# A change to a kernel

A Trainium2 kernel in raw Bass. Each change is traced through the code before it is run; then its result is given, and at the end why.

## The inputs

From the reference program:

~~~python
kernel_name = 'mk_conv_attn_hybrid_d4_conv_nchw512_r4_017889'
~~~

The reference program's inputs, by name, type and shape:

~~~text
x: float32 [8, 128, 16, 16]
L0_conv_Wq: float32 [16, 128]
L0_conv_bq: float32 [16]
L0_conv_Wk: float32 [16, 128]
L0_conv_bk: float32 [16]
L0_conv_Wv: float32 [128, 128]
L0_conv_bv: float32 [128]
L0_conv_gamma: float32 [1]
L0_conv_Wf: float32 [128, 128]
L0_conv_bn_w: float32 [128]
L0_conv_bn_b: float32 [128]
L0_conv_bn_mean: float32 [128]
L0_conv_bn_var: float32 [128]
L1_conv_Wq: float32 [64, 128]
L1_conv_bq: float32 [64]
L1_conv_Wk: float32 [64, 128]
L1_conv_bk: float32 [64]
L1_conv_Wv: float32 [128, 128]
L1_conv_bv: float32 [128]
L1_conv_Ws: float32 [16, 128]
L1_conv_bs: float32 [16]
L1_conv_We: float32 [16, 128]
L1_conv_be: float32 [16]
L2_attn_Wq: float32 [128, 128]
L2_attn_bq: float32 [128]
L2_attn_Wk: float32 [128, 128]
L2_attn_bk: float32 [128]
L2_attn_Wv: float32 [128, 128]
L2_attn_bv: float32 [128]
L2_attn_Wo: float32 [128, 128]
L2_attn_bo: float32 [128]
L2_ffn_gate_w: float32 [128, 8]
L2_ffn_gate_b: float32 [8]
L2_ffn_w1: float32 [8, 128, 512]
L2_ffn_b1: float32 [8, 512]
L2_ffn_w2: float32 [8, 512, 128]
L2_ffn_b2: float32 [8, 128]
L3_attn_Wq: float32 [128, 128]
L3_attn_Wkv: float32 [128, 256]
L3_attn_Wo: float32 [128, 128]
L3_attn_bo: float32 [128]
L3_ffn_router_w: float32 [128, 8]
L3_ffn_w1: float32 [8, 128, 256]
L3_ffn_w2: float32 [8, 256, 128]
L3_ffn_w3: float32 [8, 128, 256]
~~~

## The kernel

This version passes the check below. Parts that the changes do not touch are left out, as marked.

~~~python
from contextlib import ExitStack
import numpy as np
import concourse.bass as bass
from concourse import mybir
F32 = mybir.dt.float32
F32R = mybir.dt.float32r
BF16 = mybir.dt.bfloat16
U32, I32 = mybir.dt.uint32, mybir.dt.int32
ALU = mybir.AluOpType
ACT = mybir.ActivationFunctionType
AX = mybir.AxisListType
P = 128
B = 8
N = 256
S = N // P
T = B * N
# ... lines 17 to 19 left out
E = 8
TOPK = 2
F2 = 512
F3 = 256
CH = 512
NCH = T // CH
BLK = B * P
# ... lines 27 to 34 stand in the diff
    ("Wqk0", 3 * KD), ("Wv0", P), ("Wf0", P), ("W1", 2 * QK1 + P + KD), ("We1", KD), ("ident", P),
    ("bv0", 1), ("bn_w", 1), ("bn_b", 1), ("bn_mean", 1), ("bn_var", 1), ("bq0", 1), ("bk0", 1), ("be1", 1),
    ("gamma", 1), ("bv2", 1), ("bias1", 2 * QK1 + P + KD),
# ... lines 38 to 44 stand in the diff
_at = 0
for _name, _w in PACK:
    AT[_name] = (_at, _at + _w)
    _at += _w
NPACK = _at
class Chain:
    def __init__(self, engine, sem):
        self.engine, self.sem, self.base, self.n, self.total = engine, sem, None, 0, 0
# ... lines 53 to 68 left out
def build(nc, a, out):
    ctx = ExitStack()
    with ctx:
        def sb(name, shape, dt=F32):
            return ctx.enter_context(nc.sbuf_tensor(name, shape, dt))
        def sem(name):
            return ctx.enter_context(nc.semaphore(name))
        ps = ctx.enter_context(nc.psum_tensor("ps", [P, 8, CH], F32))
# ... lines 77 to 79 left out
        def wc(name, lo=0, hi=None, rows=P):
            x, y = AT[name]
            return w[0:rows, x + lo:(y if hi is None else x + hi)]
        ident = wc("ident")
        identb = sb("identb", [P, P], BF16)
        t = sb("t", [P, S, B, P])
        halfs = sb("halfs", [P, B])
        ones = sb("ones", [1, P])
        onesb = sb("onesb", [3, P], BF16)
        bo3p, bo3s, bo3r = sb("bo3p", [3, 3, P], BF16), sb("bo3s", [3, P], BF16), sb("bo3r", [3, P])
        stats = sb("stats", [P, S, B, 6])
# ... lines 91 to 99 stand in the diff
        braw = nc.alloc_sbuf_tensor_at("braw", [2 * E, F2 + P], F32, offset=nc.sbuf_base - 4 * (F2 + P))[:]
        xc = sb("xc", [P, S, B, P])
        lnT = sb("lnT", [P, S, BLK])
        s_zero, s_tri, s_braw, s_bH = sem("zero_rows"), sem("tri_ready"), sem("biases_loaded"), sem("biases_high")
        s_raw2 = [sem("weights2_a"), sem("weights2_b")]
        s_h2, s_l2, s_raw3, s_h3, s_l3 = sem("weights2_h"), sem("weights2_l"), sem("weights3"), sem("weights3_h"), sem("weights3_l")
        wq3H, wq3L = sb("wq3H", [P, 2 * P], F32R), sb("wq3L", [P, 2 * P], F32R)
        wk3H, wk3L = sb("wk3H", [P, 2 * P], F32R), sb("wk3L", [P, 2 * P], F32R)
        wv3H, wv3L = sb("wv3H", [P, P], F32R), sb("wv3L", [P, P], F32R)
        wo3 = sb("wo3", [P, 3, P], BF16)
        wtmp = sb("wtmp", [P, P])
# ... lines 111 to 116 stand in the diff
        s_w, s_w2, s_id = sem("packed_loaded"), sem("rest_loaded"), sem("identb_ready")
        s_set_pe, s_set_v, s_set_p = sem("setup_pe"), sem("setup_dve"), sem("setup_pool")
        s_rot = sem("rotated_ready")
        dve_s, pool_s = sem("dve_steps"), sem("pool_steps")
        L = B // 2
        xs = own("xs", [P, L, CH])
# ... lines 123 to 133 left out
        still = own("still", [P, CH])
        s_still = sem("still")
# ... lines 136 to 150 left out
        def ln_moments(dve, ch, halves, images=range(B)):
# ... lines 152 to 178 left out
        def _(sp):
            early = AT["bias1"][1]
            sp.dma_start(w[:, 0:early], a["pack"][:, 0:early]).then_inc(s_w, 16)
            for p in range(L):
                sp.dma_start(xs[:, p, :].rearrange("c (b n) -> c b n", b=2),
                             a["x"][2 * p:2 * p + 2].rearrange("b c n -> c b n")).then_inc(m[f"xs{p}"], 16)
# ... lines 185 to 192 stand in the diff
            chp.engine = pool
            chp.done(pool.memset(halfs[:], -0.5))
            chp.done(pool.memset(ones[:], 1.0))
            pool.memset(still[:], 0.0).then_inc(s_still, 1)
# ... lines 197 to 203 left out
            pool.tensor_tensor(bn_s[:], wc("bn_w"), bn_inv[:], ALU.mult).then_inc(s_set_p, 1)
# ... lines 205 to 221 left out
            pool.sem_inc(s_rot, 1)
        @block.tensor
        def _(pe):
# ... lines 225 to 230 left out
            def keep_busy(bank, n):
                for _ in range(n):
                    pe.matmul(bank, ident, w[:, 0:CH], start=True, stop=True)
# ... lines 234 to 241 left out
            def energies(p):
# ... lines 243 to 248 left out
                x.then_inc(m["ep"], 1)
# ... lines 250 to 269 left out
            def projections1(half):
                def step(p):
# ... lines 272 to 274 left out
                    for c in range(2):
                        at = (2 * half + c) * P
# ... lines 277 to 311 left out
        def _(act):
            act.wait_ge(s_set_v, 3)
            act.preload_act_table(ACT.Exp)
            def queries_keys(p):
                act.wait_ge(m["qkp"], p + 1)
                act.activation(q0[:, p, :], bank(p, 0)[0:KD], ACT.Identity, bias=wc("bq0", rows=KD)).then_inc(m["qk0"], 1)
                act.activation(k0[:, p, :], bank(p, 0)[2 * KD:3 * KD], ACT.Identity, bias=wc("bk0", rows=3 * KD)[2 * KD:]).then_inc(m["qk0"], 1)
# ... lines 319 to 329 left out
            def keys1(p):
                act.wait_ge(m["kep"], p + 1)
                act.activation(ke1[:, p, :], bank(p, 0)[0:KD], ACT.Identity, bias=wc("be1", rows=KD)).then_inc(m["ke"], 1)
# ... lines 333 to 348 left out
        def _(dve):
# ... lines 350 to 353 left out
            dve.tensor_scalar(gM[:], ps[:, 0, 0:P], wc("gamma"), None, ALU.mult).then_inc(s_set_v, 1)
            dve.tensor_scalar(bn_t[:], ps[:, 0, P:P + 1], wc("gamma"), wc("bn_mean"), ALU.mult, ALU.subtract).then_inc(s_set_v, 1)
            dve.wait_ge(s_set_p, 1)
            dve.wait_ge(s_set_v, 2)
            dve.tensor_scalar(bn_t[:], bn_t[:], bn_s[:], wc("bn_b"), ALU.mult, ALU.add).then_inc(s_set_v, 1)
# ... lines 359 to 361 left out
            def maxima(p):
                dve.wait_ge(m["ep"], p + 1)
                dve.tensor_reduce(nm0[:, p, :], banks(p).rearrange("p a (i n) -> p (a i) n", i=2), AX.X, ALU.max,
                                  negate=True).then_inc(m["nm"], 1)
            def normalise(p):
# ... lines 367 to 369 left out
                dve.tensor_tensor(A0[:, p], A0[:, p], sm0[:, p, :, None].to_broadcast([P, 4, N]), ALU.mult).then_inc(m["an"], 1)
# ... lines 371 to 373 left out
            def projected1(half):
                def step(p):
                    dve.wait_ge(m["prp"], L * half + p + 1)
                    dve.tensor_tensor(pr1[:, p, 2 * half:2 * half + 2], banks(p)[:, :, 0:272],
                                      wc("bias1")[:, None].to_broadcast([P, 2, 272]), ALU.add).then_inc(m["pr"], 1)
                return step
            def gate_sums(p):
# ... lines 381 to 383 left out
                dve.tensor_reduce(g1[:, p, :], qk1[:, p], AX.X, ALU.add).then_inc(m["z"], 1)
            def gate(p):
# ... lines 386 to 390 left out
                dve.tensor_tensor(vd1[:, p], pr1[:, p, :, 2 * QK1:2 * QK1 + P], g1[:, p, :, None].to_broadcast([P, 4, P]), ALU.mult).then_inc(m["vd"], 1)
# ... lines 392 to 395 left out
            def normalise1(p):
# ... lines 397 to 399 left out
                dve.tensor_tensor(a1[:, p], a1[:, p], sm1[:, p, :, None].to_broadcast([P, 2, KD]), ALU.mult).then_inc(m["a1"], 1)
# ... lines 401 to 422 left out
        ln = {n: sem("ln_" + n) for n in "var rst nrm".split()}
        def ln_variance(dve, ch, s):
            ch.wait()
            dve.tensor_scalar(var[:, s, :], mv[:, s, :, 1], LN_EPS, None, ALU.add).then_inc(ln["var"], 1)
        def ln_pool(pool, n, s):
            pool.wait_ge(ln["var"], S * n + s + 1)
            pool.tensor_tensor(rstd[:, s, :], var[:, s, :], halfs[:], ALU.pow).then_inc(ln["rst"], 1)
        def ln_apply(dve, n, s):
            dve.wait_ge(ln["rst"], S * n + s + 1)
# ... lines 432 to 439 left out
        def keep_busy(pe, bank, n):
            for _ in range(n):
                pe.matmul(ps[:, bank, :], ident, w[:, 0:CH], start=True, stop=True)
        def flat(banks):
            return banks.rearrange("p a b -> p (a b)")
        def ln_transposes(pe, n, done, s, bank=0, each=B):
# ... lines 446 to 508 left out
        def _(act):
            act.preload_act_table(ACT.Exp)
            def normalised(s, g):
                act.wait_ge(m2["ltp"], 2 * s + g + 1)
                act.activation(lnT[:, s, g * CH:(g + 1) * CH], ps[:, LB2 + 2 * s + g, :], ACT.Copy).then_inc(m2["lt"], 1)
# ... lines 514 to 520 left out
            def exponentials(s):
                act.wait_ge(m2["ep"], s + 1)
                act.activation(sc2[:, s], sc2[:, s], ACT.Exp).then_inc(m2["e"], 1)
            def sums(s):
                for g in range(2):
                    act.wait_ge(m2["pred"], B * s + 4 * (g + 1))
                    act.activation(oT2[:, s, g * CH:(g + 1) * CH], ps[:, OTB2 + g, :], ACT.Identity, bias=wc("bv2")).then_inc(m2["ot"], 1)
# ... lines 528 to 534 left out
            act.activation(trib[:], wc("tri"), ACT.Copy).then_inc(s_tri, 1)
# ... lines 536 to 546 left out
            act.activation(lnT[:, 0, :], flat(ps[:, 2:4, :]), ACT.Copy).then_inc(gs["lt"], 1)
        @block2.tensor
        def _(pe):
# ... lines 550 to 587 left out
            pe.wait_ge(m2["lt"], 2)
# ... lines 589 to 592 left out
            pe.wait_ge(m2["lt"], 4)
# ... lines 594 to 613 left out
        def _(dve):
# ... lines 615 to 643 left out
            def centre(s):
                dve.wait_ge(m2["red"], B * (s + 1))
                sc = sc2[:, s]
                chv.done(dve.tensor_reduce(mx2[:, s], sc.rearrange("p q k h -> p q h k"), AX.X, ALU.max))
                chv.wait()
                dve.tensor_tensor(sc, sc, mx2[:, s][:, :, None].to_broadcast([P, B, B, H]), ALU.subtract).then_inc(m2["ep"], 1)
            def normalise(s):
# ... lines 651 to 655 left out
                dve.tensor_tensor(sc2[:, s], sc2[:, s], mx2[:, s][:, :, None].to_broadcast([P, B, B, H]), ALU.mult).then_inc(m2["pn"], 1)
# ... lines 657 to 690 left out
        c3 = {n: sem("chunk3_" + n) for n in "var rst nrm tp xh xl".split()}
        c4 = {n: sem("chunk4_" + n) for n in "var rst nrm tp".split()}
# ... lines 693 to 700 left out
        def pair_apply(dve, c, cs=c3):
# ... lines 702 to 705 left out
            k.then_inc(cs["nrm"], 1)
        def pair_bank(c, cs):
            return ps[:, c if cs is c4 else 6 + c % 2, :]
        def pair_transposes(pe, c, cs=c3):
            pe.wait_ge(cs["nrm"], c + 1)
# ... lines 711 to 713 left out
        def pair_high(act, c, cs=c3):
            act.wait_ge(cs["tp"], c + 1)
            act.activation(xH[:, c * CH:(c + 1) * CH], pair_bank(c, cs), ACT.Copy).then_inc(cs["xh"], 1)
        def pair_low(dve, c, cs=c3):
            dve.wait_ge(cs["xh"], c + 1)
            cols = slice(c * CH, (c + 1) * CH)
            dve.tensor_tensor(xL[:, cols], pair_bank(c, cs), xH[:, cols].bitcast(F32), ALU.subtract).then_inc(cs["xl"], 1)
        def pair_columns(c):
# ... lines 722 to 735 stand in the diff
                        x = dve.scalar_tensor_tensor(t[:, s, b, :], y_rows(k, s, b), gk[:, row(layer, s, b), k:k + 1],
                                                     t[:, s, b, :], ALU.mult, ALU.add)
                chv.done(x)
                chv.wait()
        def row(layer, s, b):
# ... lines 741 to 748 stand in the diff
        gathered = [sem(f"ex_gathered{c}") for c in range(NCH)]
        def experts(layer, wHL, n_up, hid, gate_w, gate_b):
            hc = hid // P
            up_cols = n_up * hid
            room.close()
            R, GR = S * B, S * B // 2
            lg = own(f"lg_{layer}", [P, R, E])
            pg = own(f"pg_{layer}", [P, R, E])
            rk = own(f"rk_{layer}", [P, R, E])
            sel = own(f"sel_{layer}", [P, R, TOPK, E])
            gmx = own(f"gmx_{layer}", [P, R])
            cmp = own(f"cmp_{layer}", [P, R, E, E])
# ... lines 761 to 771 stand in the diff
            hraw = own(f"hraw_{layer}", [P, 2, hid])
            hH = hidden[:, 0, 0:2 * hid].rearrange("p (a n) -> p a n", a=2)
            hL = hidden[:, 1, 0:2 * hid].rearrange("p (a n) -> p a n", a=2)
            yo = own(f"yo_{layer}", [P, NYO, P])
            outT = own(f"outT_{layer}", [P, NCH, CH]) if layer == 1 else None
            z0 = {n: layer * counted for n, counted in FIRST.items()}
            ld0 = [layer * 16 * len(range(n, NT, NXG)) for n in range(NXG)]
            st0 = [layer * 16 * len(range(n, NT, NYO)) for n in range(NYO)]
# ... lines 780 to 812 stand in the diff
                        sp.dma_start(out.rearrange("b c n -> c b n")[:, 2 * c:2 * c + 2, :],
                                     outT[:, c, :].rearrange("c (b n) -> c b n", b=2)).then_inc(z["fst"], 16)
                    sp.wait_ge(z["fst"], z0["fst"] + 16 * NCH)
            @blk.gpsimd
            def _(pool):
                chp.engine = pool
                if layer == 0:
                    ln_pool(pool, nn, 1)
                else:
# ... lines 822 to 836 stand in the diff
                        pool.tensor_tensor(wl[:], wc(name), wh[:].bitcast(F32), ALU.subtract).then_inc(w3["l"], 1)
                    pool.wait_ge(w3["h"], 4)
                    pool.tensor_tensor(wtmp[:], wc("Wo3"), wo3[:, 0], ALU.subtract).then_inc(w3["r"], 1)
                    pool.wait_ge(w3["r"], 1)
                    pool.wait_ge(w3["h"], 5)
                    pool.tensor_tensor(wo3[:, 2], wtmp[:], wo3[:, 1], ALU.subtract).then_inc(w3["o"], 1)
# ... lines 843 to 848 left out
                    chp.done(pool.tensor_tensor(bo3p[:, 2], bo3r[:], bo3p[:, 1], ALU.subtract))
                    chp.wait()
                    for i in range(3):
                        chp.done(pool.tensor_scalar(bo3p[:, i], bo3p[:, i], wc("ident", i, i + 1, rows=3), None, ALU.mult))
                    chp.wait()
                    chp.done(pool.tensor_tensor(bo3s[:], bo3p[:, 0], bo3p[:, 1], ALU.add))
# ... lines 855 to 868 stand in the diff
                    act.preload_act_table(ACT.Exp)
                    for name, wh in (("Wq3", wq3H[:]), ("Wk3", wk3H[:]), ("Wv3", wv3H[:]), ("Wo3", wo3[:, 0])):
                        act.activation(wh, wc(name), ACT.Copy).then_inc(w3["h"], 1)
                    for g in range(2):
                        act.wait_ge(gs["ltp"], 2 + g)
                        act.activation(lnT[:, 1, g * CH:(g + 1) * CH], ps[:, 2 + g, :], ACT.Copy).then_inc(z["lt"], 1)
                else:
                    for c in range(NCH):
                        act.wait_ge(c4["tp"], c + 1)
                        act.activation(pair_columns(c), pair_bank(c, c4), ACT.Copy).then_inc(z["lt"], 1)
                for g in range(2):
                    act.wait_ge(z["ep"], z0["ep"] + g + 1)
                    act.activation(pg[:, GR * g:GR * (g + 1), :], lg[:, GR * g:GR * (g + 1), :], ACT.Exp).then_inc(z["e"], 1)
# ... lines 882 to 885 left out
                def high(j):
                    act.wait_ge(z["xt"], z0["xt"] + j + 1)
                    if j >= NX:
                        act.wait_ge(z["up"], z0["up"] + j - NX + 1)
                    act.activation(xa[:, j % NX, :], ps[:, XB + j % 2, 0:P], ACT.Copy).then_inc(z["xh"], 1)
                def activated(j):
                    act.wait_ge(z["up"], z0["up"] + j + 1)
                    if j >= 2:
                        act.wait_ge(z["ht"], z0["ht"] + j - 1)
                    act.activation(hraw[:, j % 2, :], ps[:, HB + j % 2, 0:hid], ACT.Gelu if layer == 0 else ACT.Silu).then_inc(z["act"], 1)
                def hidden_high(j):
                    act.wait_ge(z["ht"], z0["ht"] + j + 1)
                    if j >= 2:
                        act.wait_ge(z["yp"], z0["yp"] + j - 1)
                    act.activation(hH[:, j % 2, :], ps[:, HTB + j % 2, 0:hid], ACT.Copy).then_inc(z["hH"], 1)
# ... lines 901 to 909 left out
                if layer == 1:
                    for c in range(NCH):
                        act.wait_ge(z["ftp"], z0["ftp"] + c + 1)
                        act.activation(outT[:, c, :], ps[:, c, :], ACT.Copy).then_inc(z["fo"], 1)
            @blk.tensor
            def _(pe):
                def logits(r, columns):
                    return pe.matmul(ps[:, LGB[r // GR], r * E:(r + 1) * E], columns, wc(gate_w), start=True, stop=True)
                if layer == 0:
                    for s in range(S):
                        for b in range(B):
                            if s == 0:
                                pe.wait_ge(gs["lt"], 1)
                            elif b % 4 == 0:
                                pe.wait_ge(z["lt"], z0["lt"] + 1 + b // 4)
                            x = logits(row(0, s, b), lnT[:, s, b * P:(b + 1) * P])
                        x.then_inc(z["lgp"], 1)
                        if s == 0:
                            ln_transposes(pe, nn, gs["ltp"], 1, 0, 4)
                else:
                    for c in range(NCH):
                        pair_transposes(pe, c, c4)
                    for c in range(NCH):
                        pe.wait_ge(z["lt"], z0["lt"] + c + 1)
                        for i in range(4):
                            x = logits(row(1, i % 2, 2 * c + i // 2), pair_columns(c)[:, i * P:(i + 1) * P])
                        if c % 2 == 1:
                            x.then_inc(z["lgp"], 1)
                def ranks(g):
                    pe.wait_ge(z["mask"], z0["mask"] + g + 1)
                    lo, end = GR * g, GR * (g + 1) + g
                    o = ps[:, RKB[g], 0:(R + 1) * E].rearrange("p (r e) -> p r e", e=E)
                    pe.matmul(o[:, lo:end], trib[:], maskb[:, lo:end, :], start=True, stop=False)
                    for r in range(end - 1):
                        n = end - max(r + 1, lo)
                        x = pe.matmul(o[:, end - n:end], onesPb[:], maskb[:, r:r + 1, :].to_broadcast([P, n, E]), start=False, stop=r == end - 2)
                    x.then_inc(z["rank"], 1)
# ... lines 947 to 952 stand in the diff
                    pe.wait_ge(z["oh"], z0["oh"] + 1)
                def tile_expert(j):
                    return pe.value_load(ej[0:1, j:j + 1], min_val=0, max_val=E - 1)
                def transposed(j):
                    pe.wait_ge(ld[j % NXG], ld0[j % NXG] + 16 * (j // NXG + 1))
                    if j >= 2:
                        pe.wait_ge(z["xl"], z0["xl"] + j - 1)
                    pe.transpose(ps[:, XB + j % 2, 0:P], xg[:, j % NXG, :], ident).then_inc(z["xt"], 1)
                def up(j):
                    e = tile_expert(j)
                    pe.wait_ge(z["xl"], z0["xl"] + j + 1)
                    if j >= 2:
                        pe.wait_ge(z["act"] if layer == 0 else z["hm"], j - 1)
# ... lines 966 to 971 left out
                    pe.matmul(o, xa[:, j % NX, :], wl, start=False, stop=True).then_inc(z["up"], 1)
                def hidden_transposed(j):
                    pe.wait_ge(z["act"] if layer == 0 else z["hm"], j + 1)
                    if j >= 2:
                        pe.wait_ge(z["hL"], z0["hL"] + j - 1)
                    for h in range(hc):
                        x = pe.transpose(ps[:, HTB + j % 2, h * P:(h + 1) * P], hraw[:, j % 2, h * P:(h + 1) * P], ident)
                    x.then_inc(z["ht"], 1)
                def down(j):
                    e = tile_expert(j)
                    pe.wait_ge(z["hL"], z0["hL"] + j + 1)
                    if j >= 2:
                        pe.wait_ge(z["yo"], z0["yo"] + j - 1)
# ... lines 985 to 993 left out
                    x.then_inc(z["yp"], 1)
# ... lines 995 to 1005 left out
                if layer == 1:
                    for c in range(NCH):
                        pe.wait_ge(z["fin"], z0["fin"] + c + 1)
                        for i in range(4):
                            x = pe.transpose(ps[:, c, i * P:(i + 1) * P], t[:, i % 2, 2 * c + i // 2, :], ident)
                        x.then_inc(z["ftp"], 1)
            @blk.vector
            def _(dve):
                chv.engine = dve
                def chained(x):
                    chv.done(x)
                    chv.wait()
                def centred(g):
                    rows = slice(GR * g, GR * (g + 1))
                    dve.wait_ge(z["lgp"], z0["lgp"] + g + 1)
# ... lines 1021 to 1026 left out
                    dve.tensor_tensor(lg[:, rows], lg[:, rows], gmx[:, rows, None].to_broadcast([P, GR, E]), ALU.subtract).then_inc(z["ep"], 1)
                def masked(g):
                    rows = slice(GR * g, GR * (g + 1))
                    dve.wait_ge(z["e"], z0["e"] + g + 1)
# ... lines 1031 to 1033 left out
                    if g == 0:
                        dve.wait_ge(z["clear"], z0["clear"] + 1)
                    for i in range(E):
                        def expert_i(n):
                            return pg[:, rows, i:i + 1].to_broadcast([P, GR, n])
                        if i > 0:
                            x = dve.tensor_tensor(cmp[:, rows, i, 0:i], pg[:, rows, 0:i], expert_i(i), ALU.is_ge)
                        if i + 1 < E:
                            x = dve.tensor_tensor(cmp[:, rows, i, i + 1:E], pg[:, rows, i + 1:E], expert_i(E - 1 - i), ALU.is_gt)
# ... lines 1043 to 1091 stand in the diff
                        chained(dve.tensor_tensor(gk[:], gk[:], gmx[:, :, None].to_broadcast([P, R, TOPK]), ALU.mult))
                if layer == 0:
                    ln_apply(dve, nn, 1)
                else:
                    ln_moments(dve, chv, range(S), (6, 7))
                    pair_variance(dve, chv, 3, c4)
                    for c in range(1, NCH):
                        pair_apply(dve, c, c4)
# ... lines 1100 to 1109 stand in the diff
                    dve.tensor_tensor(xb[:, j % NX, :], ps[:, XB + j % 2, 0:P], xa[:, j % NX, :].bitcast(F32),
                                      ALU.subtract).then_inc(z["xl"], 1)
                def multiplied(j):
                    dve.wait_ge(z["act"], z0["act"] + j + 1)
                    dve.tensor_tensor(hraw[:, j % 2, :], hraw[:, j % 2, :], ps[:, HB + j % 2, hid:2 * hid], ALU.mult).then_inc(z["hm"], 1)
                def hidden_low(j):
                    dve.wait_ge(z["hH"], z0["hH"] + j + 1)
                    dve.tensor_tensor(hL[:, j % 2, :], ps[:, HTB + j % 2, 0:hid], hH[:, j % 2, :].bitcast(F32), ALU.subtract).then_inc(z["hL"], 1)
                def result(j):
                    dve.wait_ge(z["yp"], z0["yp"] + j + 1)
                    if j >= NYO:
                        dve.wait_ge(st[j % NYO], st0[j % NYO] + 16 * (j // NYO))
                    o = ps[:, YB + j % 2, 0:2 * P]
                    dve.tensor_reduce(yo[:, j % NYO, :], o.rearrange("p (i n) -> p n i", i=2), AX.X, ALU.add).then_inc(z["yo"], 1)
                low(0)
                low(1)
                for p in range(NT + 2):
# ... lines 1127 to 1130 left out
                    if p >= 2:
                        result(p - 2)
                    if p + 2 < NT:
                        low(p + 2)
                    if layer == 0 and 3 <= p < 3 + E:
# ... lines 1136 to 1141 stand in the diff
                        dve.sem_inc(z["fin"], 1)
        room.close()
        wHL3 = ctx.enter_context(nc.sbuf_tensor("wHL3", [P, E, 2, 3 * F3], F32R, side="right"))
        wraw3 = nc.alloc_sbuf_tensor_at("wraw3", [P, E, 2, 3 * F3], F32, offset=nc.sbuf_top)
        experts(0, wHL2, 1, F2, "gate2", "gateb2")
# ... lines 1147 to 1167 left out
        def images(engine, step, around=None):
# ... lines 1169 to 1182 left out
        def fragment(b, g, n):
            return b + (g + n) // 4, (g + n) % 4 // 2, (g + n) % 2
        def ahead(b, g, n):
            return (b, g + n) if g + n < 4 else (b + 1, g + n - 4)
        def by_head(x):
# ... lines 1188 to 1199 stand in the diff
                if b >= 2:
                    pool.wait_ge(m3["v"], b - 1)
                if b % 2 == 0:
                    pool.wait_ge(m3["vf"], max(b // 2, 1))
# ... lines 1204 to 1206 left out
                pool.tensor_tensor(r, v, vp3[:, b, :, :, 0, :], ALU.subtract).then_inc(m3["vr"], 1)
# ... lines 1208 to 1210 left out
                pool.tensor_tensor(vp3[:, b, :, :, 2, :], r, vp3[:, b, :, :, 1, :], ALU.subtract).then_inc(m3["v"], 1)
            split_values(0)
            for b in range(1, B):
                pool.wait_ge(m3["sb"], 4 * b + 1)
# ... lines 1215 to 1218 left out
        def _(act):
# ... lines 1220 to 1224 left out
            def rounded(b, g):
                i = 4 * b + g
                act.wait_ge(m3["sp"], i + 1)
                if not (isinstance(b, int) and i < 2):
                    act.wait_ge(m3["ex"], 4 * (i - 1))
                act.activation(s3[:, g % 2], ps[:, SB + 2 * (g % 2):SB + 2 * (g % 2) + 2, :].rearrange("p a (s n) -> p (a s) n", s=2), ACT.Copy).then_inc(m3["sb"], 1)
# ... lines 1231 to 1273 left out
        def _(pe):
# ... lines 1275 to 1286 left out
            def scores(b, g):
# ... lines 1288 to 1290 left out
                if not (isinstance(b, int) and i < 2):
                    pe.wait_ge(m3["sb"], i - 1)
# ... lines 1293 to 1298 left out
                x.then_inc(m3["sp"], 1)
# ... lines 1300 to 1340 left out
            pe.wait_ge(c3["xl"], 1)
            for n in range(4):
                project(*fragment(0, 0, n), bank=n)
            def project_values(c):
                pe.wait_ge(c3["xl"], c + 1)
# ... lines 1346 to 1385 left out
        def _(dve):
# ... lines 1387 to 1395 left out
            def centre(b, g):
                dve.wait_ge(m3["sb"], 4 * b + g + 1)
# ... lines 1398 to 1401 left out
                for r in range(4):
                    dve.tensor_scalar(s3[:, g % 2, r, :], s3[:, g % 2, r, :], mx3[:, g, r:r + 1], None, ALU.subtract).then_inc(m3["sub"], 1)
            def normalise(b, g):
# ... lines 1405 to 1407 left out
                for r in range(4):
                    dve.tensor_scalar(p3[:, g % 2, r, :], p3[:, g % 2, r, :], sm3[:, g, r:r + 1], None, ALU.mult).then_inc(m3["p"], 1)
# ... lines 1410 to 1414 left out
            def gather(b, half):
                dve.wait_ge(m3["op"], 4 * b + 2 * half + 2)
                if half == 0 and (not isinstance(b, int) or b > 0):
                    dve.wait_ge(m3["otp"], b)
                with nc.allow_low_precision(reason="the reference's output here is bfloat16; the sum itself is float32"):
                    dve.tensor_reduce(by_head(o3b[:])[:, :, 4 * half:4 * half + 4, :],
                                      ps[:, OB, 0:384].rearrange("p (s h a d) -> p s h d a", s=S, h=4, a=3),
                                      AX.X, ALU.add).then_inc(m3["o"], 1)
# ... lines 1423 to 1435 left out
            def summed(c):
# ... lines 1437 to 1488 left out
def _layout(inp):
    def rows(v):
        return np.tile(np.asarray(v).reshape(1, -1), (P, 1))
# ... lines 1492 to 1497 left out
    def slots(x):
        return np.repeat(x.reshape(P, H, 1, DH), 2, axis=2).reshape(P, 2 * H * DH)
# ... lines 1500 to 1504 left out
    parts = {
# ... lines 1506 to 1512 left out
        "bn_mean": col(inp["L0_conv_bn_mean"]), "bn_var": col(inp["L0_conv_bn_var"]),
        "bq0": col(inp["L0_conv_bq"]), "bk0": np.concatenate([np.zeros((2 * KD, 1)), col(inp["L0_conv_bk"])[:P - 2 * KD]]), "be1": col(inp["L1_conv_be"]),
        "gamma": rows(inp["L0_conv_gamma"]), "bv2": col(inp["L2_attn_bv"]),
        "kmask": np.where(np.arange(P) % (2 * DH) < DH, 0.0, -1.0)[:, None],
# ... lines 1517 to 1524 stand in the diff
    pack = np.concatenate([np.asarray(parts[n], np.float32) for n, _ in PACK], 1)
    def down(x, hid):
        return x.reshape(E, hid // P, P, P).transpose(0, 2, 1, 3).reshape(E, P, hid)
    ex2 = np.concatenate([inp["L2_ffn_w1"], down(inp["L2_ffn_w2"], F2)], 2)
    b12 = np.tile(np.concatenate([inp["L2_ffn_b1"], inp["L2_ffn_b2"]], 1), (2, 1))
# ... lines 1530 to 1541 left out
~~~

## The check

Each version is built for the chip and then run in the instruction-level simulator with its race detector on. The run must end, and the outputs must be finite and agree with the reference within bounds. A version can fail by a data race, a semaphore race, a deadlock, NaN or inf, wrong values, a read of memory that it has not written, or a refusal by the build. The simulator fills memory that was never written with NaN and refuses most reads of bytes that still belong to an earlier tile.

## Change 1, to the kernel above

~~~diff
--- before.py
+++ after.py
@@ -27,8 +27,7 @@
 TM = P
 NT = (TOPK * T + E * (TM - 1)) // TM
 TROWS = E * T // TM
-ROWS = (TROWS + E) * TM
-NXG, NX, NYO = 8, 4, 3
+NXG, NX, NYO = 6, 4, 3
 BN_EPS = 1e-5
 LN_EPS = 1e-5
 PACK = [
@@ -38,7 +37,7 @@
     ("Wqkv2", 3 * P), ("Wqk2r", 2 * P), ("Wo2", P), ("gate2", E),
     ("Wq3", 2 * P), ("Wk3", 2 * P), ("Wv3", P), ("Wo3", P), ("router3", E), ("kmask", 1),
     ("bqk2", 2 * P), ("bqk2r", 2 * P), ("bo2", P), ("gateb2", E),
-    ("tri", P), ("steps", TROWS // E), ("upto", E * E), ("tiles", NT), ("regions", E), ("expert", 1), ("lowrow", 1),
+    ("tri", P), ("upto", E * E), ("iota", P), ("place", 1), ("expert", 1), ("lowrow", 1),
     ("bo3", P), ("cosq", B * DH), ("sinq", B * DH), ("cosk", B * DH), ("sink", B * DH),
     ]
 AT = {}
@@ -91,9 +90,8 @@
         mv = sb("mv", [P, S, B, 2])
         var = sb("var", [P, S, B])
         rstd = sb("rstd", [P, S, B])
-        xs_d = nc.dram_tensor("slots_in", [ROWS, P], F32, kind="Internal").ap()
-        ys_d = nc.dram_tensor("slots_out", [NT * TM, P], F32, kind="Internal").ap()
-        idx, idy = sb("idx", [P, S * B, TOPK], U32), sb("idy", [P, S * B, TOPK], U32)
+        xs_d = nc.dram_tensor("rows_in", [1 + TOPK * T, P], F32, kind="Internal").ap()
+        ys_d = nc.dram_tensor("rows_out", [1 + TOPK * T + NT * TM, P], F32, kind="Internal").ap()
         gk = sb("gk", [P, S * B, TOPK])
         trib, onesPb = sb("trib", [P, P], BF16), sb("onesPb", [P, P], BF16)
         bH, biases = sb("bH", [2 * E, F2 + P], F32R), sb("biases", [2 * E, F2 + P], F32R)
@@ -111,6 +109,10 @@
         wb2 = sb("wb2", [P, B, 2 * P])
         bb2 = sb("bb2", [P, B, 2 * P])
         hidden = nc.alloc_sbuf_tensor_at("hidden", [P, 2, B * 2 * P], F32R, offset=nc.sbuf_base - 2 * 4 * B * 2 * P)
+        lanes = nc.alloc_sbuf_tensor_at("lanes", [P, S * B * TOPK, P], BF16, offset=nc.sbuf_base - 2 * 4 * B * 2 * P)
+        rowno = nc.alloc_sbuf_tensor_at("rowno", [P, S * B * TOPK, 2, NT], BF16, offset=nc.sbuf_base - 4 * B * 2 * P)
+        hits = nc.alloc_sbuf_tensor_at("hits", [P, S * B * TOPK, NT], BF16,
+                                       offset=nc.sbuf_base - 4 * B * 2 * P + 2 * S * B * TOPK * 2 * NT)
         room = ExitStack()
         def own(name, shape, dt=F32):
             return room.enter_context(nc.sbuf_tensor(name, shape, dt))
@@ -185,8 +187,7 @@
             sp.dma_start(w[:, early:], a["pack"][:, early:]).then_inc(s_w2, 16)
             sp.dma_start(braw, a["b12"]).then_inc(s_braw, 16)
             sp.wait_ge(s_still, 1)
-            sp.dma_start(xs_d.rearrange("(p a q) c -> p a (q c)", p=P, q=CH // P),
-                         still[:, None, :].to_broadcast([P, ROWS // P // (CH // P), CH])).then_inc(s_zero, 16)
+            sp.dma_start(xs_d[0:1], still[0:1, 0:P]).then_inc(s_zero, 16)
             sp.wait_ge(s_zero, 16)
         @block.gpsimd
         def _(pool):
@@ -722,14 +723,17 @@
             return lnT[:].rearrange("p s n -> p (s n)")[:, c * CH:(c + 1) * CH]
         def y_rows(k, s, b):
             return xc[:, s, b, :] if k == 0 else lnT[:, s, b * P:(b + 1) * P]
-        def gather(pool, layer, c):
-            for b in (2 * c, 2 * c + 1):
-                for s in range(S):
-                    for k in range(TOPK):
-                        pool.indirect_dma_start(y_rows(k, s, b), None, ys_d[:],
-                                                bass.IndirectOffsetOnAxis(idy[:, row(layer, s, b), k:k + 1], 0)).then_inc(gathered[c], 16)
+        def by_place(dram, layer, k, s, images):
+            d = dram[1 + k * T:1 + (k + 1) * T]
+            return d.rearrange("(s b p) c -> s p b c" if layer == 0 else "(b s p) c -> s p b c", s=S, b=B)[s][:, images]
+        def fetch(sp, layer, c):
+            images = slice(2 * c, 2 * c + 2)
+            for s in range(S):
+                sp.dma_start(xc[:, s, images, :], by_place(ys_d, layer, 0, s, images)).then_inc(gathered[c], 16)
+                sp.dma_start(lnT[:, s, 2 * c * P:(2 * c + 2) * P].rearrange("p (b c) -> p b c", b=2),
+                             by_place(ys_d, layer, 1, s, images)).then_inc(gathered[c], 16)
         def combine(dve, layer, c):
-            dve.wait_ge(gathered[c], (layer + 1) * 16 * 2 * S * TOPK)
+            dve.wait_ge(gathered[c], (layer + 1) * 16 * S * TOPK)
             for k in range(TOPK):
                 for b in (2 * c, 2 * c + 1):
                     for s in range(S):
@@ -741,8 +745,9 @@
             return s * B + b if layer == 0 else b * S + s
         def place(layer, r):
             return (r // B, r % B) if layer == 0 else (r % S, r // S)
-        FIRST = dict(lt=2, lgp=2, ep=2, e=2, mask=2, rank=2, idx=2, clear=1, tab=1, sc=16 * TOPK * S * B, xt=NT, xh=NT, xl=NT, up=NT,
-                     act=NT, hm=0, ht=NT, hH=NT, hL=NT, yp=NT, yo=NT, stored=1, fin=0, ftp=0, fo=0, fst=0, oh=0)
+        CHK = 4
+        FIRST = dict(lt=2, lgp=2, ep=2, e=2, mask=2, rank=2, one=CHK, map=1, idx=1, idy=1, clear=1, tab=1, xst=16 * S * TOPK, xt=NT, xh=NT, xl=NT, up=NT,
+                     act=NT, hm=0, ht=NT, hH=NT, hL=NT, yp=NT, yo=NT, fin=0, ftp=0, fo=0, fst=0, oh=0)
         z = {n: sem("ex_" + n) for n in FIRST}
         ld = [sem(f"ex_ld{n}") for n in range(NXG)]
         st = [sem(f"ex_st{n}") for n in range(NYO)]
@@ -761,11 +766,16 @@
             maskb = own(f"maskb_{layer}", [P, R + 1, E], BF16)
             counts = own(f"counts_{layer}", [P, E])
             many = own(f"many_{layer}", [P, E, TROWS // E])
-            ntile, ctile, spare = own(f"ntile_{layer}", [P, E]), own(f"ctile_{layer}", [P, E]), own(f"spare_{layer}", [P, E])
+            ntile, ctile, begin = own(f"ntile_{layer}", [P, E]), own(f"ctile_{layer}", [P, E]), own(f"begin_{layer}", [P, E])
             upto = own(f"upto_{layer}", [P, E, E])
-            past, skip = own(f"past_{layer}", [P, NT, E]), own(f"skip_{layer}", [P, NT, E])
-            ejf, rtf = own(f"ejf_{layer}", [P, NT]), own(f"rtf_{layer}", [P, NT])
-            ej, rt = own(f"ej_{layer}", [P, NT], I32), own(f"rt_{layer}", [P, NT], I32)
+            past = own(f"past_{layer}", [P, NT, E])
+            ejf = own(f"ejf_{layer}", [P, NT])
+            ej = own(f"ej_{layer}", [P, NT], I32)
+            idx, idy = own(f"idx_{layer}", [P, NT], U32), own(f"idy_{layer}", [P, NT], U32)
+            idf, aside = own(f"idf_{layer}", [P, NT]), own(f"aside_{layer}", [P, NT])
+            pos = own(f"pos_{layer}", [P, TOPK, R], I32)
+            parts = own(f"parts_{layer}", [P, 2, R * TOPK], I32)
+            tile_of, lane_of = own(f"tile_of_{layer}", [P, R * TOPK]), own(f"lane_of_{layer}", [P, R * TOPK])
             oh = own(f"oh_{layer}", [2 * E, NT], F32R)
             xg = own(f"xg_{layer}", [P, NXG, P])
             xa, xb = own(f"xa_{layer}", [P, NX, P], F32R), own(f"xb_{layer}", [P, NX, P], F32R)
@@ -780,33 +790,25 @@
             nn = 1 + layer
             XB, HB, HTB, YB = 0, 2, 4, 6
             LGB, RKB = (6, 4), (7, 5)
+            MB, FILL, FILL1, FILL2 = 1, 3, 16, 14
             blk = room.enter_context(nc.Block())
-            def slot_rows(dram, at):
-                return dram.rearrange("(n p) c -> n p c", p=TM)[bass.ds(at, 1)].rearrange("a p c -> p (a c)")
             @blk.sync
             def _(sp):
                 if layer == 0:
                     sp.dma_start(wraw3[:, :, 1, :], a["ex3"].rearrange("e p n -> p e n")).then_inc(s_raw3, 16)
-                def tile_row(j):
-                    return sp.value_load(rt[0:1, j:j + 1], min_val=0, max_val=ROWS // TM - 1)
-                def load(j):
-                    if j >= NXG:
-                        sp.wait_ge(z["xt"], z0["xt"] + j - NXG + 1)
-                    sp.dma_start(xg[:, j % NXG, :], slot_rows(xs_d, tile_row(j))).then_inc(ld[j % NXG], 16)
-                def store(j):
-                    sp.wait_ge(z["yo"], z0["yo"] + j + 1)
-                    sp.dma_start(ys_d[j * TM:(j + 1) * TM], yo[:, j % NYO, :]).then_inc(st[j % NYO], 16)
-                sp.wait_ge(z["tab"], z0["tab"] + 1)
-                sp.wait_ge(z["sc"], z0["sc"] + 16 * TOPK * R)
-                for j in range(NXG):
-                    load(j)
-                for j in range(NT):
-                    store(j)
-                    if j + NXG < NT:
-                        load(j + NXG)
+                    for s in range(S):
+                        sp.wait_ge(ln["nrm"], S * nn + s + 1)
+                        for k in range(TOPK):
+                            sp.dma_start(by_place(xs_d, layer, k, s, slice(0, B)), xc[:, s]).then_inc(z["xst"], 16)
+                else:
+                    sp.wait_ge(c4["nrm"], NCH)
+                    for s in range(S):
+                        for k in range(TOPK):
+                            sp.dma_start(by_place(xs_d, layer, k, s, slice(0, B)), xc[:, s]).then_inc(z["xst"], 16)
                 for n in range(NYO):
                     sp.wait_ge(st[n], st0[n] + 16 * len(range(n, NT, NYO)))
-                sp.sem_inc(z["stored"], 1)
+                for c in range(NCH):
+                    fetch(sp, layer, c)
                 if layer == 1:
                     for c in range(NCH):
                         sp.wait_ge(z["fo"], z0["fo"] + c + 1)
@@ -822,15 +824,6 @@
                     pair_pool(pool, 3, c4)
                 pool.memset(cmp[:], 0.0)
                 pool.memset(maskb[:, R:R + 1, :], 0.0).then_inc(z["clear"], 1)
-                for g in range(2):
-                    pool.wait_ge(z["idx"], z0["idx"] + g + 1)
-                    if layer == 0 and g == 0:
-                        pool.wait_ge(s_zero, 16)
-                    for r in range(GR * g, GR * (g + 1)):
-                        s, b = place(layer, r)
-                        for k in range(TOPK):
-                            pool.indirect_dma_start(xs_d[0:E * T], bass.IndirectOffsetOnAxis(idx[:, r, k:k + 1], 0),
-                                                    xc[:, s, b, :], None).then_inc(z["sc"], 16)
                 if layer == 0:
                     for i, (name, wh, wl) in enumerate((("Wq3", wq3H, wq3L), ("Wk3", wk3H, wk3L), ("Wv3", wv3H, wv3L))):
                         pool.wait_ge(w3["h"], i + 1)
@@ -855,14 +848,26 @@
                     chp.wait()
                     chp.done(pool.tensor_tensor(bo3s[:], bo3s[:], bo3p[:, 2], ALU.add))
                     chp.wait()
-                    for e in range(E):
-                        pool.wait_ge(s_h3, e + 1)
-                        pool.tensor_tensor(wHL3[:, e, 1, :], wraw3[:, e, 1, :], wHL3[:, e, 0, :].bitcast(F32),
-                                           ALU.subtract).then_inc(s_l3, 1)
-                else:
-                    pool.wait_ge(z["stored"], z0["stored"] + 1)
-                    for c in range(NCH):
-                        gather(pool, layer, c)
+                def gather(j):
+                    if j >= NXG:
+                        pool.wait_ge(z["xt"], z0["xt"] + j - NXG + 1)
+                    pool.indirect_dma_start(xg[:, j % NXG, :], None, xs_d[:],
+                                            bass.IndirectOffsetOnAxis(idx[:, j:j + 1], 0)).then_inc(ld[j % NXG], 16)
+                def scatter(j):
+                    pool.wait_ge(z["yo"], z0["yo"] + j + 1)
+                    pool.indirect_dma_start(ys_d[:], bass.IndirectOffsetOnAxis(idy[:, j:j + 1], 0),
+                                            yo[:, j % NYO, :], None).then_inc(st[j % NYO], 16)
+                if layer == 0:
+                    pool.wait_ge(s_zero, 16)
+                pool.wait_ge(z["xst"], z0["xst"] + 16 * S * TOPK)
+                pool.wait_ge(z["idx"], z0["idx"] + 1)
+                for j in range(NXG):
+                    gather(j)
+                pool.wait_ge(z["idy"], z0["idy"] + 1)
+                for j in range(NT):
+                    scatter(j)
+                    if j + NXG < NT:
+                        gather(j + NXG)
             @blk.scalar
             def _(act):
                 if layer == 0:
@@ -947,6 +952,14 @@
                 pe.wait_ge(s_tri, 1)
                 for g in range(2):
                     ranks(g)
+                keep_busy(pe, FILL, FILL1)
+                for q in range(CHK):
+                    pe.wait_ge(z["one"], z0["one"] + q + 1)
+                    for i in range(q * R * TOPK // CHK, (q + 1) * R * TOPK // CHK):
+                        x = pe.matmul(ps[:, MB, 0:2 * NT], lanes[:, i, :], rowno[:, i].rearrange("p a n -> p (a n)"),
+                                      start=i == 0, stop=i == R * TOPK - 1)
+                x.then_inc(z["map"], 1)
+                keep_busy(pe, FILL, FILL2)
                 pe.wait_ge(s_l2 if layer == 0 else s_l3, E)
                 pe.wait_ge(z["tab"], z0["tab"] + 1)
                 if layer == 0:
@@ -1043,49 +1056,65 @@
                     chained(x)
                     chained(dve.tensor_reduce(rk[:, rows], cmp[:, rows], AX.X, ALU.add))
                     dve.tensor_scalar(maskb[:, rows], rk[:, rows], TOPK - 0.5, None, ALU.is_lt).then_inc(z["mask"], 1)
-                def slots(g):
-                    rows = slice(GR * g, GR * (g + 1))
-                    dve.wait_ge(z["rank"], z0["rank"] + g + 1)
-                    rankb = ps[:, RKB[g], 0:R * E].rearrange("p (r e) -> p r e", r=R)[:, rows]
-                    chained(dve.tensor_tensor(lg[:, rows], rankb, wc("regions")[:, None].to_broadcast([P, GR, E]), ALU.add))
-                    for k in range(TOPK):
-                        x = dve.scalar_tensor_tensor(sel[:, rows, k, :], rk[:, rows], float(k), lg[:, rows], ALU.is_equal, ALU.mult)
-                    chained(x)
-                    with nc.allow_low_precision(reason="a row's number: one whole number and zeros, summed in float32"):
-                        dve.tensor_reduce(idx[:, rows], sel[:, rows], AX.X, ALU.add).then_inc(z["idx"], 1)
-                def tables():
-                    chained(dve.tensor_copy(counts[:], ps[:, RKB[1], R * E:(R + 1) * E]))
+                def starts():
+                    dve.wait_ge(z["rank"], z0["rank"] + 2)
+                    chained(dve.tensor_scalar(counts[:], ps[:, RKB[1], R * E:(R + 1) * E], 1.0 / TM, None, ALU.mult))
                     chained(dve.tensor_tensor(many[:], counts[:, :, None].to_broadcast([P, E, TROWS // E]),
-                                              wc("steps")[:, None].to_broadcast([P, E, TROWS // E]), ALU.is_gt))
+                                              wc("iota", 0, TROWS // E)[:, None].to_broadcast([P, E, TROWS // E]), ALU.is_gt))
                     chained(dve.tensor_reduce(ntile[:], many[:], AX.X, ALU.add))
-                    dve.tensor_scalar(spare[:], ntile[:], -1.0, float(TROWS // E), ALU.mult, ALU.add)
                     chained(dve.tensor_tensor(upto[:], ntile[:, None].to_broadcast([P, E, E]), wc("upto").rearrange("p (i e) -> p i e", i=E), ALU.mult))
                     chained(dve.tensor_reduce(ctile[:], upto[:], AX.X, ALU.add))
-                    chained(dve.tensor_tensor(past[:], ctile[:, None].to_broadcast([P, NT, E]), wc("tiles")[:, :, None].to_broadcast([P, NT, E]), ALU.is_le))
-                    dve.tensor_reduce(ejf[:], past[:], AX.X, ALU.add)
-                    chained(dve.tensor_tensor(skip[:], past[:], spare[:, None].to_broadcast([P, NT, E]), ALU.mult))
-                    chained(dve.tensor_reduce(rtf[:], skip[:], AX.X, ALU.add))
-                    dve.tensor_tensor(rt[:], rtf[:], wc("tiles"), ALU.add)
+                    chained(dve.tensor_tensor(begin[:], ctile[:], ntile[:], ALU.subtract))
+                def slots():
+                    for g in range(2):
+                        rows = slice(GR * g, GR * (g + 1))
+                        rankb = ps[:, RKB[g], 0:R * E].rearrange("p (r e) -> p r e", r=R)[:, rows]
+                        x = dve.scalar_tensor_tensor(lg[:, rows], begin[:, None].to_broadcast([P, GR, E]), float(TM), rankb, ALU.mult, ALU.add)
+                    chained(x)
+                    for k in range(TOPK):
+                        x = dve.scalar_tensor_tensor(sel[:, :, k, :], rk[:], float(k), lg[:], ALU.is_equal, ALU.mult)
+                    chained(x)
+                    with nc.allow_low_precision(reason="a slot's number: one whole number and zeros, summed in float32"):
+                        chained(dve.tensor_reduce(pos[:].rearrange("p k r -> p r k"), sel[:], AX.X, ALU.add))
+                    flatpos = pos[:].rearrange("p k r -> p (k r)")
+                    dve.tensor_scalar(parts[:, 0], flatpos, 7, None, ALU.logical_shift_right)
+                    chained(dve.tensor_scalar(parts[:, 1], flatpos, TM - 1, None, ALU.bitwise_and))
+                    dve.tensor_copy(tile_of[:], parts[:, 0])
+                    chained(dve.tensor_copy(lane_of[:], parts[:, 1]))
+                    RK = R * TOPK
+                    chained(dve.tensor_tensor(hits[:], tile_of[:, :, None].to_broadcast([P, RK, NT]),
+                                              wc("iota", 0, NT)[:, None].to_broadcast([P, RK, NT]), ALU.is_equal))
+                    dve.tensor_scalar(rowno[:, :, 0], hits[:], wc("place"), None, ALU.mult)
+                    dve.scalar_tensor_tensor(rowno[:, :, 1], wc("iota", 0, RK)[:, :, None].to_broadcast([P, RK, NT]), float(P), hits[:], ALU.mult, ALU.mult)
+                    for q in range(CHK):
+                        some = slice(q * RK // CHK, (q + 1) * RK // CHK)
+                        dve.tensor_tensor(lanes[:, some], lane_of[:, some, None].to_broadcast([P, RK // CHK, P]),
+                                          wc("iota")[:, None].to_broadcast([P, RK // CHK, P]), ALU.is_equal).then_inc(z["one"], 1)
+                def tables():
+                    chained(dve.tensor_tensor(past[:], ctile[:, None].to_broadcast([P, NT, E]), wc("iota", 0, NT)[:, :, None].to_broadcast([P, NT, E]), ALU.is_le))
+                    chained(dve.tensor_reduce(ejf[:], past[:], AX.X, ALU.add))
                     chained(dve.tensor_scalar(ejf[:], ejf[:], float(E - 1), None, ALU.min))
                     dve.tensor_copy(ej[:], ejf[:]).then_inc(z["tab"], 1)
                     if layer == 0:
                         dve.wait_ge(s_bH, 1)
                         dve.scalar_tensor_tensor(biases[:], bH[:].bitcast(F32), wc("lowrow", rows=2 * E), braw, ALU.mult, ALU.add)
                         dve.tensor_scalar(oh[:], ejf[0:2 * E, :], wc("expert", rows=2 * E), None, ALU.is_equal).then_inc(z["oh"], 1)
+                def rows_of_slots():
+                    dve.wait_ge(z["map"], z0["map"] + 1)
+                    byparts = ps[:, MB, 0:2 * NT].rearrange("p (a n) -> p n a", a=2)
+                    with nc.allow_low_precision(reason="a row's number: two whole numbers, summed in float32"):
+                        dve.tensor_reduce(idx[:], byparts, AX.X, ALU.add).then_inc(z["idx"], 1)
+                    dve.tensor_scalar(aside[:], wc("iota", 0, NT), float(TM), wc("place"), ALU.mult, ALU.add)
+                    dve.wait_ge(z["idx"], z0["idx"] + 1)
+                    chained(dve.tensor_copy(idf[:], idx[:]))
+                    chained(dve.tensor_scalar(aside[:], aside[:], float(TOPK * T), None, ALU.add))
+                    chained(dve.scalar_tensor_tensor(aside[:], idf[:], 0.0, aside[:], ALU.is_equal, ALU.mult))
+                    dve.tensor_tensor(idy[:], idf[:], aside[:], ALU.add).then_inc(z["idy"], 1)
                 def gates():
                     for k in range(TOPK):
                         x = dve.scalar_tensor_tensor(sel[:, :, k, :], rk[:], float(k), pg[:], ALU.is_equal, ALU.mult)
                     chained(x)
                     chained(dve.tensor_reduce(gk[:], sel[:], AX.X, ALU.add))
-                    chained(dve.tensor_tensor(ctile[:], ctile[:], ntile[:], ALU.subtract))
-                    chained(dve.scalar_tensor_tensor(ctile[:], ctile[:], float(TM), wc("regions"), ALU.mult, ALU.subtract))
-                    chained(dve.tensor_tensor(lg[:], lg[:], ctile[:, None].to_broadcast([P, R, E]), ALU.add))
-                    for k in range(TOPK):
-                        x = dve.scalar_tensor_tensor(sel[:, :, k, :], rk[:], float(k), lg[:], ALU.is_equal, ALU.mult)
-                    chained(x)
-                    with nc.allow_low_precision(reason="a row's number: one whole number and zeros, summed in float32"):
-                        x = dve.tensor_reduce(idy[:], sel[:], AX.X, ALU.add)
-                    chained(x)
                     if layer == 1:
                         chained(dve.tensor_reduce(gmx[:], gk[:], AX.X, ALU.add))
                         chained(dve.reciprocal(gmx[:], gmx[:]))
@@ -1100,10 +1129,11 @@
                 centred(0)
                 masked(0)
                 centred(1)
-                slots(0)
                 masked(1)
-                slots(1)
+                starts()
+                slots()
                 tables()
+                rows_of_slots()
                 gates()
                 def low(j):
                     dve.wait_ge(z["xh"], z0["xh"] + j + 1)
@@ -1136,6 +1166,10 @@
                         if p == 3:
                             dve.wait_ge(s_raw3, 16)
                         dve.tensor_copy(wHL3[:, p - 3, 0, :], wraw3[:, p - 3, 1, :]).then_inc(s_h3, 1)
+                    if layer == 0 and 4 + E <= p < 4 + 2 * E:
+                        e = p - 4 - E
+                        dve.wait_ge(s_h3, e + 1)
+                        dve.tensor_tensor(wHL3[:, e, 1, :], wraw3[:, e, 1, :], wHL3[:, e, 0, :].bitcast(F32), ALU.subtract).then_inc(s_l3, 1)
                 if layer == 1:
                     for c in range(NCH):
                         combine(dve, layer, c)
@@ -1188,12 +1222,8 @@
             return x.rearrange("p s (h d) -> p s h d", h=H)
         @block4.gpsimd
         def _(pool):
-            gather(pool, 0, 0)
-            gather(pool, 0, 1)
             pair_pool(pool, 0)
-            gather(pool, 0, 2)
             pair_pool(pool, 1)
-            gather(pool, 0, 3)
             pair_pool(pool, 2)
             pair_pool(pool, 3)
             def split_values(b):
@@ -1517,8 +1547,8 @@
         "bias1": rows(np.concatenate([inp[f"L1_conv_b{n}"] for n in "qkvs"])),
         "bqk2": rows(np.concatenate([bq, bk])), "bqk2r": rows(np.concatenate([swap(bq), swap(bk)])),
         "bo2": rows(inp["L2_attn_bo"]), "gateb2": rows(inp["L2_ffn_gate_b"]), "bo3": rows(inp["L3_attn_bo"]),
-        "tri": np.triu(np.ones((P, P)), 1), "steps": rows(np.arange(TROWS // E) * TM), "upto": rows(np.tril(np.ones((E, E)))),
-        "tiles": rows(np.arange(NT)), "regions": rows(np.arange(E) * T), "expert": np.arange(P)[:, None] % E,
+        "tri": np.triu(np.ones((P, P)), 1), "upto": rows(np.tril(np.ones((E, E)))),
+        "iota": rows(np.arange(P)), "place": np.arange(P)[:, None] + 1.0, "expert": np.arange(P)[:, None] % E,
         "lowrow": np.where(np.arange(P) < E, 0.0, -1.0)[:, None],
         "cosq": rows(cos * DH ** -0.5), "sinq": rows(sin * DH ** -0.5), "cosk": rows(cos), "sink": rows(sin),
     }
~~~

### Trace

1. The diff, in order.
   - Constants: `NXG` goes from 8 to 6; `ROWS` goes.
   - Pack: `steps`, `tiles`, `regions` go; `iota` and `place` come.
   - DRAM: `xs_d` has 1+TOPK*T rows, `ys_d` 1+TOPK*T+NT*TM. `idx`/`idy` leave the persistent space.
   - Aliases `lanes`, `rowno`, `hits` lie over `hidden`.
   - The zero fill writes only row 0.
   - `gather` of results becomes plain `fetch` on SP, and the `gathered` target changes.
   - `FIRST` gains `one`, `map`, `idy`, `xst`.
   - SP stores `xc` to `xs_d`; Pool gathers inputs and scatters results by tile.
   - PE gains filler in bank 3 and a 32-matmul group in bank 1.
   - DVE gets `starts`, `slots`, `tables`, `rows_of_slots`, and the wHL3 low part. Block 4 loses its gathers.

2. Sizes. T=2048, R=16, TOPK=2, NT=(4096+1016)//128=39. `hidden` is 2·2048·4=16384 bytes. `lanes` is 32·128·2=8192 and fills the first half. `rowno` is 32·2·39·2=4992 at the half mark. `hits` starts at 2·32·2·39=4992 past it, 2496 long, ending at 7488<8192. No overlap among them. The room shrinks (`skip` 1248 and two `xg` slots 1024 go, about 1.3 KB comes); persistent space grows by 264-256=8 bytes.

3. Do `lanes`/`rowno` collide with `hH`/`hL`? PE reads both in the map group. `hidden_high(0)` waits `z["ht"]`, incremented by a later PE transpose; the Trainium skill (TensorE) states that MATMULs complete in program order, so the reads are over. `hL` follows `hH`. `wb2`/`bb2` owned these bytes, but the block already gives them to `hidden`. Closed.

4. Numbers. `counts`=count/128, exact; `many` compares with iota 0..15, giving the ceiling. `begin`=inclusive sum minus own. `pos`=begin·128+rank, stored [k, r]. Shift by 7 and mask 127 act on int32; the skill says bit-vector mode passes raw bits. `lanes[p,i,:]` marks the lane, `rowno[p,i,0,n]`=(p+1)·hit and `rowno[p,i,1,n]`=i·128·hit. All are bf16-exact: up to 128, and at most 31·128 with a five-bit factor. Sum for i=0,p=0: 1. For i=17,p=5: 6+2176=2182=1+2048+1·128+5. For i=31,p=127: 4096, the last row. `by_place` in layer 0 is (s b p), matching s*B+b; in layer 1 (b s p), matching b*S+s. Empty lanes sum to 0, the zero row.

5. Scatter targets. `aside`=128n+p+1+4096 runs from 4097 to 4096+38·128+128=9088; `ys_d` has 9089 rows. Filled slots use 1..4096, each once. Indices in one DMA are unique, and fetch rows 1..4096 are all written.

6. DVE reads after writes. `parts` are chained before the copies, `lane_of` before `hits` and `lanes`, `hits` before `rowno`. `x` of the last `lg` or `sel` write stands for its earlier sibling, since ScalarE/VectorE queues are strict FIFO. `idf` is read after chaining, and `idx` after DVE's own wait on `z["idx"]`. The first `aside` write precedes the chained `idf` copy. `rowno` precedes the lanes chunks whose `one` PE awaits. Closed.

7. PSUM. Does DVE reading bank 1 meet `transposed(1)` writing XB+1=1? That transpose waits `ld[1]`; its gather is issued after Pool passes `z["idx"]`, which the bank-1 reduce increments. Ordered. Does filler in bank 3 meet ACT's reads? In layer 0 PE passed `z["lt"]` 2 at b=4 before the last logits; in layer 1 it passed all four. DVE's rank reads are in 7 and 5. The map group opens once with `start=i == 0`; the filler before and after targets another bank and does not clear its bits. `start`/`stop` at i=0 and 31 fit. Output 78 fp32 columns fits a bank.

8. Semaphores. `one` gets 4, waits z0+1..4. `xst`: 4 DMAs·16=64=16·S·TOPK, awaited in full. `gathered[c]`: 2 per s, 4·16=64, target (layer+1)·64. `map`, `idx`, `idy` get 1 each. `ld` for n=0 counts tiles 0,6,..36: 7; for n=5: 6; `ld0` uses the same range. Tile 6's gather waits xt 1, after PE consumed ld[0]=16, so one DMA per semaphore is in flight. `st` likewise: `result(3)` waits st[0]≥16 before yo lets scatter(3) go; last j=38 waits st[2]≥192.

9. Does NXG=6 deadlock? Gather(j+6) follows scatter(j), needing yo(j). PE `transposed(j+6)` already waits xl for tile j+4, and DVE issues `low(j+4)` at p=j+2 after `result(j)`. So yo(j) was required before that transpose anyway. Gather 6 needs yo(0); last gather 38 follows scatter(32). `result(j)` needs scatter(j-3), behind gather(j+2), which needs xt(j-4): past. Pool's earlier `w3["h"]` waits in layer 0, up to 4, depend on ACT copies issued at its block's start; the wait for 5 depends on a later ACT copy, which is ahead of `high(0)` and behind none of Pool's gathers or scatters. No cycle.

10. DRAM and xc order. Gathers wait `s_zero` and full `xst`. The xst stores read `xc` after `ln["nrm"]` 3 and 4, or c4 nrm 4; `ln_apply`'s increment is in left-out lines, though its rst numbering has the same form. `fetch` overwrites xc/lnT after all `st`; st follows Pool's xst wait and yo, itself behind PE's logits and transposes. Reads of `ys_d` thus follow every scatter. In layer 0 the fetches may outlive the block, but `combine` waits the full 64 before reading, and xc/lnT stay allocated. Layer 1 scatters come after those combines. Concurrent scatters hit unique rows.

11. wHL3 low part: H at p=3..10, L at p=12..19 of 41 trips, with `s_h3` waited; the in-place subtraction is elementwise and both inputs start at partition 0. Eight `s_l3` increments match E. All operands are SBUF, legal on DVE; Pool touches no PSUM. Gates use `pg`, `rk`, `sel`, all still live; `sel` was consumed by the chained `pos` reduce.

12. Nothing found fails. The riskiest new access is the bank-1 map read beside `transposed(1)`, closed by `pool.wait_ge(z["idx"], z0["idx"] + 1)` ahead of the gathers; the residue is the unseen `nrm` increment and the builder's handling of integer immediates. The forecast is a pass.

Verdict before the run: it passes the check (chance of passing: 82 in 100).

### Result

The version passed the check. It also gave the right result on a Trainium2 chip.

## Why change 1 passed

A near version failed with a data race:

~~~text
PsumBankConflict: PSUM bank conflict (core 0): PE WRITE(ps) and the earlier DVE READ(ps) both use PSUM bank 1, partitions 0-31, and nothing orders them: the earlier instruction is DVE instruction #293 and engine PE is only synchronized with DVE instructions through #291.
Prior Instruction I-5381 : DVE TensorReduce out=[dt.float32@idf_0_set:[[39, 128], [1, 39]]] in=[dt.float32@ps_set+512:[[4096, 128], [1, 39], [39, 2]]] op=AluOpType.add axis=AxisListType.X  update:S[dve_steps]++1
[cut]
~~~

From that version to this one:

~~~diff
--- before.py
+++ after.py
@@ -1106,5 +1106,6 @@
                         dve.tensor_reduce(idx[:], byparts, AX.X, ALU.add).then_inc(z["idx"], 1)
                     dve.tensor_scalar(aside[:], wc("iota", 0, NT), float(TM), wc("place"), ALU.mult, ALU.add)
-                    chained(dve.tensor_reduce(idf[:], byparts, AX.X, ALU.add))
+                    dve.wait_ge(z["idx"], z0["idx"] + 1)
+                    chained(dve.tensor_copy(idf[:], idx[:]))
                     chained(dve.tensor_scalar(aside[:], aside[:], float(TOPK * T), None, ALU.add))
                     chained(dve.scalar_tensor_tensor(aside[:], idf[:], 0.0, aside[:], ALU.is_equal, ALU.mult))
~~~

The riskiest place is PSUM bank 1. DVE reads the map there (`MB` is 1), and `transposed(1)` later writes bank `XB + 1`, also 1.

PE has one path of order from that read. The bank-1 reduce increments `z["idx"]`. Pool passes `pool.wait_ge(z["idx"], z0["idx"] + 1)` before `gather(1)`, and PE waits `ld[1]` before the transpose. Gathers 0 to 5 do not wait for `idy`. The path therefore covers DVE work only up to the `idx` reduce, which must be the last read of bank 1. `chained(dve.tensor_copy(idf[:], idx[:]))` keeps it so by reading SBUF. `dve.wait_ge(z["idx"], z0["idx"] + 1)` orders DVE's own read after write.

The near version reduced `byparts` a second time into `idf`. Its message names that TensorReduce as #293, updating `dve_steps`, with PE synchronized only through #291. Counting back over `aside`, #291 is the `idx` reduce. The message does not print the PE instruction; it is likely `transposed(1)`.

The rule, that two engines on one bank and quadrant need an order, is in the message and in the Trainium skill's PSUM page, which adds that the hardware raises an error and does not arbitrate. The near version on a chip is not run.

The trace in hindsight. Step 7 decided it, following the bank-1 reduce through `z["idx"]`, the gather and `ld[1]` to the transpose. Step 6 supplied the other half, that `idf` copies `idx` in SBUF, though neither step says outright that the `idx` reduce is the last bank-1 read.

Recounted: 9088 against 9089 rows, 2182 for i=17 and p=5, 64 for `xst`, 192 for `st[2]`, 41 trips.

Step 10 rested on the left-out increment in `ln_apply`, and step 12 left the integer immediates open. The pass and the correct chip result settle both for this kernel.

To carry over. When a semaphore on the first read of a PSUM result releases another engine to write the same bank, check that no later read of that bank follows that increment without an order of its own before the write; here the second use comes from the SBUF copy, behind a wait for it.
